# A change to a kernel

A Trainium2 kernel in raw Bass. Each change is traced through the code before it is run; then its result is given, and at the end why.

## The inputs

From the reference program:

~~~python
kernel_name = 'mk_gnn_preln_d2_gnn_r64_4edf25'
~~~

The reference program's inputs, by name, type and shape:

~~~text
x: float32 [100000, 64]
src: int32 [25000]
dst: int32 [25000]
edge_attr_32: float32 [25000, 32]
L0_gnn_W: float32 [64, 128]
L0_gnn_b: float32 [64]
L1_gnn_msg_w1: float32 [2, 96, 64]
L1_gnn_msg_b1: float32 [2, 64]
L1_gnn_msg_w2: float32 [2, 64, 64]
L1_gnn_msg_b2: float32 [2, 64]
L1_gnn_upd_w1: float32 [128, 64]
L1_gnn_upd_b1: float32 [64]
L1_gnn_upd_w2: float32 [64, 64]
L1_gnn_upd_b2: float32 [64]
~~~

## The kernel

This version passes the check below. Parts that the changes do not touch are left out, as marked.

~~~python
import concourse.bass as bass
from concourse import mybir
from collections import namedtuple
# ... lines 4 to 9 stand in the diff
def gnn_program(nc, x, src, dst, edge_attr, gnn_w, gnn_b, msg_w1, msg_b1, msg_w2, msg_b2,
                upd_w1, upd_b1, upd_w2, upd_b2, out):
    N, D = x.shape
    E = src.shape[0]
    DE = edge_attr.shape[1]
    P = 128
    G = 16
    CHUNK = P * G
    NFULL = N // CHUNK
    STEPS = NFULL + 1
    PREST = (N - NFULL * CHUNK) // G
    assert PREST * G + NFULL * CHUNK == N
    Q = 4
    T = STEPS * Q
    assert (T - Q) * P < E <= T * P
    EPAD = T * P
    TF = E // P
    EREST = E - TF * P
    H = T // 2
    UNROLL = 4
    assert STEPS % UNROLL == 1
    GD = G * D
    QD = Q * D
    NBLK = GD // P
    R1 = D + 1
    EPS = 1e-5
    SENT = 1 << 17
    x1_d = nc.dram_tensor("x1_scratch", (N + EPAD, D), FP32, kind="Internal").ap()
    agg_d = nc.dram_tensor("agg_scratch", (N + EPAD, D), FP32, kind="Internal").ap()
    ctx = ExitStack()
    with ctx:
        def sb(name, shape, dt=FP32):
            return ctx.enter_context(nc.sbuf_tensor(name, shape, dt))
        def pb(name, cols):
            return ctx.enter_context(nc.psum_tensor(name, [P, cols], FP32))
        def sem(name):
            return ctx.enter_context(nc.semaphore(name))
        def sems(name, n):
            return [sem(f"{name}{k}") for k in range(n)]
# ... lines 49 to 54 stand in the diff
        src_idx = sb("src_idx", [P, T], I32)
        end_idx = sb("end_idx", [P, T], I32)
        dst_f = sb("dst_f", [P, T])
        next_f = sb("next_f", [P, T])
        spare_f = sb("spare_f", [P, T])
        spare_i = sb("spare_i", [P, T], I32)
        dst_pair = sb("dst_pair", [P, T, 2])
        w_raw = sb("w_raw", [P, 2, P])
        w_bd = sb("w_bd", [P, 2, P])
        u1_bd = sb("u1_bd", [P, P])
        u2_bd = sb("u2_bd", [P, P])
        w1h = sb("w1h", [P, 2, P])
        w1e = sb("w1e", [P, Q, P])
# ... lines 68 to 72 left out
        b2sum = sb("b2sum", [D, P])
        b2u = sb("b2u", [1, Q, D])
# ... lines 75 to 90 stand in the diff
        stats = sb("stats", [P, 3, G + Q])
        stat = stats[:, :, 0:G]
        state = stats[:, :, G:G + Q]
        eps = sb("eps", [P, 1])
        cols = [sb(f"cols{k}", [P, Q, 2]) for k in range(2)]
# ... lines 96 to 101 left out
        hid = [sb(f"hid{k}", [P, Q * P]) for k in range(2)]
        psD = pb("psD", 512)
        psT = [pb(f"psT{k}", 512) for k in range(2)]
        psY = pb("psY", 1024)
        psE = pb("psE", 512)
        psR = pb("psR", 512)
        psH = pb("psH", 512)
# ... lines 109 to 115 stand in the diff
            with eng.Fori(1, turns + 1 - peel) as k:
                for u in range(UNROLL):
                    body(k * UNROLL + u, k, u)
            for k in range(turns + 1 - peel, turns):
                for u in range(UNROLL):
                    body(k * UNROLL + u, k, u)
            body(STEPS - 1, turns, 0)
        FILLED_ROWS = 3
        psP = [psD, psH]
        w_loaded = sem("w_loaded")
        rows_loaded = sem("rows_loaded")
        filled = sem("filled")
        pool_const = sem("pool_const")
        rows_conv = sem("rows_conv")
        idxT = sem("idxT")
# ... lines 131 to 136 stand in the diff
        agg_zeroed = sem("agg_zeroed")
        a_x = sems("a_x", UNROLL)
        a_gath = sems("a_gath", UNROLL)
        a_stored = sems("a_stored", UNROLL)
        a_scat = sems("a_scat", UNROLL)
        b_x = sems("b_x", UNROLL)
        b_agg = sems("b_agg", 2)
        b_gath = sems("b_gath", UNROLL)
        b_ea = sems("b_ea", UNROLL)
        b_scat = sems("b_scat", UNROLL)
        b_stored = sems("b_stored", UNROLL)
        def stage(prefix, names):
# ... lines 149 to 162 stand in the diff
            return t[bass.ds(i * CHUNK, CHUNK), :].rearrange("(p g) d -> p (g d)", p=P)
        def node_rest(t):
            return t[NFULL * CHUNK:N, :].rearrange("(p g) d -> p (g d)", p=PREST)
        @block.sync
        def _(sp):
            sp.wait_ge(filled, FILLED_ROWS)
            for k, (v, first) in enumerate(((src, 0), (dst, 0), (dst, 1))):
# ... lines 170 to 175 left out
                             v[first + H * P:first + full * P].rearrange("(q c) -> q c", c=P)
                             ).then_inc(rows_loaded, 16)
# ... lines 178 to 183 stand in the diff
                for half in range(2):
                    sp.dma_start(w_raw[lo:lo + D, half, lo:lo + D], gnn_w[:, half * D:(half + 1) * D]
                                 ).then_inc(w_loaded, 16)
                sp.dma_start(u1_bd[lo:lo + D, lo:lo + D], upd_w1[0:D, :]).then_inc(w_loaded, 16)
                sp.dma_start(u2_bd[lo:lo + D, lo:lo + D], upd_w2[:, :]).then_inc(w_loaded, 16)
                for layer in range(2):
                    sp.dma_start(w1h[lo:lo + D, a, layer * D:(layer + 1) * D], msg_w1[layer, 0:D, :]
                                 ).then_inc(w_loaded, 16)
                sp.dma_start(ub1c[lo:lo + D, :], upd_b1.rearrange("(f o) -> f o", o=1)).then_inc(w_loaded, 16)
                sp.dma_start(b2c[:, a:a + 1], msg_b2[a, :].rearrange("(f o) -> f o", o=1)
                             ).then_inc(w_loaded, 16)
            for q in range(Q):
                for layer in range(2):
                    sp.dma_start(w1e[q * DE:(q + 1) * DE, q, layer * D:(layer + 1) * D],
                                 msg_w1[layer, D:D + DE, :]).then_inc(w_loaded, 16)
# ... lines 199 to 206 stand in the diff
                else:
                    sp.dma_start(xin[u][:, :], node_chunk(t, i)).then_inc(landed[u], 16)
            def store_x(t, i, u, stored):
                if isinstance(i, int) and i == STEPS - 1:
                    sp.dma_start(node_rest(t), xin[u][0:PREST, :]).then_inc(stored[u], 16)
                else:
# ... lines 213 to 218 stand in the diff
                g1 = min(per, g0 + G)
# ... lines 220 to 239 stand in the diff
                if isinstance(i, int) and i == STEPS - 1:
                    e0 = i * Q * P
# ... lines 242 to 247 left out
                else:
                    sp.dma_start(ea[u][:, :].rearrange("p (q c) -> p q c", c=DE),
# ... lines 250 to 259 stand in the diff
                    sp.dma_start(agg[s][:, :], node_chunk(agg_d, i)).then_inc(b_agg[s], 16)
# ... lines 261 to 285 stand in the diff
                                           in1=xv, op0=ALU.mult, op1=ALU.add).then_inc(s.xc, 1)
        def norm_square(act, s, i, centered, squared):
            act.wait_ge(s.xc, i + 1)
            wait(act, s.ss, i)
            nc.scalar.activation(squared[:, :], centered[:, :], ACT.Square, scale=D ** -0.5).then_inc(s.sq, 1)
        def norm_var(dve, s, i, squared, st):
            dve.wait_ge(s.sq, i + 1)
            nc.vector.tensor_reduce(st[:, 1, :], squared[:, :].rearrange("p (g d) -> p g d", d=D), AX.X,
                                    ALU.add).then_inc(s.ss, 1)
        def norm_std(act, s, i, st):
            act.wait_ge(s.ss, i + 1)
            nc.scalar.activation(st[:, 1, :], st[:, 1, :], ACT.Sqrt, bias=eps[:, 0:1]).then_inc(s.std, 1)
        def norm_rstd(dve, s, i, st):
            dve.wait_ge(s.std, i + 1)
            nc.vector.reciprocal(st[:, 2, :], st[:, 1, :]).then_inc(s.rstd, 1)
        def norm_relu(dve, s, i, centered, st, to, done=None):
            n = st.shape[2]
            dve.wait_ge(s.rstd, i + 1)
            nc.vector.scalar_tensor_tensor(out=to[:, :].rearrange("p (g d) -> p g d", d=D),
                                           in0=centered[:, :].rearrange("p (g d) -> p g d", d=D), scalar=0.0,
                                           in1=st[:, 2, :].unsqueeze(2).to_broadcast([P, n, D]),
                                           op0=ALU.max, op1=ALU.mult).then_inc(done or s.h, 1)
        def transposes(to, of, n, done):
            for j in range(n):
                last = nc.tensor.transpose(to[:, j * P:(j + 1) * P], of[:, j * P:(j + 1) * P], ident[:, :])
            last.then_inc(done, 1)
        def dst_columns(i, b):
            return nc.vector.tensor_copy(cols[b][:, :, :], dst_pair[:, bass.ds(i * Q, Q), :])
        def dst_rows(pe, s, i, b):
            pe.wait_ge(s.cols, i + 1)
            wait(pe, s.same, i)
            for q in range(Q):
                last = nc.tensor.transpose(psD[:, q * P:(q + 1) * P], cols[b][:, q, 0:1].to_broadcast([P, P]),
                                           ident[:, :])
            last.then_inc(s.dstb, 1)
        def dst_compare(dve, s, i, b):
            dve.wait_ge(s.dstb, i + 1)
            wait(dve, s.run_pe, Q * (i - 1))
            nc.vector.tensor_tensor(
# ... lines 325 to 342 stand in the diff
            dve.wait_ge(s.run, (i + 1) * Q)
            nc.vector.tensor_scalar(rdeg[:, 0:Q], run[b][:, :, D], by, None, op).then_inc(s.deg, 1)
            dve.wait_ge(s.deg, i + 1)
            nc.vector.reciprocal(rdeg[:, Q:2 * Q], rdeg[:, 0:Q]).then_inc(s.rdeg, 1)
            dve.wait_ge(s.rdeg, i + 1)
            nc.vector.tensor_tensor(edge_rows[:, bass.ds(i * QD, QD)].rearrange("p (q d) -> p q d", d=D),
                                    run[b][:, :, 0:D], rdeg[:, Q:2 * Q].unsqueeze(2).to_broadcast([P, Q, D]),
                                    ALU.mult).then_inc(s.rows, 1)
        @block.gpsimd
        def _(pool):
# ... lines 353 to 359 stand in the diff
                                    fill=0.0, base=1 - P, channel_multiplier=1).then_inc(pool_const, 1)
            def gather(table, j, landed):
                wait(pool, landed[j % UNROLL], 16 * Q * (j // UNROLL))
# ... lines 363 to 367 left out
            def scatter(table, j, landed, op):
                wait(pool, landed[j % UNROLL], 16 * Q * (j // UNROLL))
                for t in range(j * Q, (j + 1) * Q):
                    nc.gpsimd.indirect_dma_start(
                        out=table, out_offset=bass.IndirectOffsetOnAxis(ap=end_idx[:, t:t + 1], axis=0),
                        in_=edge_rows[:, t * D:(t + 1) * D], in_offset=None, compute_op=op
                    ).then_inc(landed[j % UNROLL], 16)
            pool.wait_ge(idx_ready, 2)
# ... lines 376 to 384 stand in the diff
                pool.wait_ge(a_scat[u], 16 * Q * ((STEPS - 1 - u) // UNROLL + 1))
            for j in range(STEPS):
                gather(x1_d[:, :], j, b_gath)
# ... lines 388 to 394 stand in the diff
                nc.vector.memset(rows_i[k][:, :], pad).then_inc(filled, 1)
            for t, v in fills:
                nc.vector.memset(t[:], v).then_inc(filled, 1)
# ... lines 398 to 407 stand in the diff
            nc.vector.tensor_copy(src_idx[:, :], psH[:, 0:T]).then_inc(idx_ready, 1)
            dve.wait_ge(idxT, 2)
            nc.vector.tensor_copy(dst_f[:, :], psE[:, 0:T]).then_inc(prep, 1)
            nc.vector.tensor_copy(dst_pair[:, :, 0], psE[:, 0:T]).then_inc(prep, 1)
            dve.wait_ge(idxT, 3)
            nc.vector.tensor_copy(next_f[:, :], psR[:, 0:T]).then_inc(prep, 1)
            nc.vector.memset(dst_pair[:, 0:1, 1], -1.0).then_inc(prep, 1)
            dve.wait_ge(prep, 6)
            nc.vector.tensor_scalar(dst_pair[:, 1:T, 1], dst_f[:, 0:T - 1], sel[:, 0:1], sel[:, 1:2],
                                    ALU.mult, ALU.add).then_inc(prep, 1)
            dve.wait_ge(prep, 7)
            nc.vector.tensor_tensor(next_f[:, :], next_f[:, :], dst_f[:, :], ALU.not_equal).then_inc(prep, 1)
            nc.vector.tensor_tensor(dst_f[:, :], dst_f[:, :], spare_f[:, :], ALU.subtract).then_inc(prep, 1)
            dve.wait_ge(prep, 9)
# ... lines 422 to 432 stand in the diff
            nc.vector.tensor_copy(w2t[:, :], psT[1][0:D, 0:P]).then_inc(w_prep, 1)
            dve.wait_ge(w_pe, 2)
            nc.vector.tensor_copy(w2u[:, :], psY[:, 0:D]).then_inc(w_prep, 1)
            nc.vector.tensor_copy(b2u[:, :, :], psY[0:1, D:2 * D].unsqueeze(1).to_broadcast([1, Q, D])
                                  ).then_inc(w_prep, 1)
            def edge_view(i):
# ... lines 439 to 529 stand in the diff
                nc.scalar.copy(eaT[b][:, :], psE[:, QD:QD + P]).then_inc(be.eaT, 1)
                act.wait_ge(be.hid_pe, i + 1)
                wait(act, be.w, i - 1)
                nc.scalar.activation(hid[b][:, :], psH[:, :], ACT.Relu, bias=b1c[:, 0:1]).then_inc(be.hid, 1)
                act.wait_ge(be.w, i + 1)
# ... lines 535 to 547 stand in the diff
                    nc.scalar.activation(hid[half][:, :], psP[half][:, :], ACT.Relu, bias=ub1c[:, 0:1]
                                         ).then_inc((bd.r0, bd.r1)[half], 1)
# ... lines 550 to 556 stand in the diff
                    last = nc.tensor.transpose(to[:, a * H:(a + 1) * H], rows_f[k][:, a * P:(a + 1) * P],
                                               ident[0:H, 0:H])
                last.then_inc(idxT, 1)
            pe.wait_ge(w_loaded, 16 * W_DMAS)
# ... lines 561 to 612 stand in the diff
                    nc.tensor.matmul(psH[:, a * QD:(a + 1) * QD], w1h[:, a, :], hTe[b][:, :], start=a == 0,
                                     stop=False)
                pe.wait_ge(be.eaT, i + 1)
                for q in range(Q):
                    at = ((q % 2) * 2 + q // 2) * P
                    last = nc.tensor.matmul(psH[:, at:at + P], w1e[:, q, :], eaT[b][:, :], start=False,
# ... lines 619 to 623 left out
                for q in range(Q):
                    at = ((q % 2) * 2 + q // 2) * P
                    last = nc.tensor.matmul(psY[:, q * D:(q + 1) * D], hid[b][:, at:at + P], w2u[:, :],
# ... lines 627 to 630 left out
            def step_bd(i, k, u):
# ... lines 632 to 634 left out
                for half in range(2):
                    pe.wait_ge((bd.hT0, bd.hT1)[half], i + 1)
                    wait(pe, (bd.r0, bd.r1)[half], i)
                    nc.tensor.matmul(psP[half][:, :], u1_bd[:, :], hT[b][:, half * 512:(half + 1) * 512],
                                     start=True, stop=False)
                    for j in range(4):
                        at = half * 512 + j * P
# ... lines 642 to 648 stand in the diff
def kernel(**inputs):
    import numpy as _np
# ... lines 651 to 664 left out
~~~

## The check

Each version is built for the chip and then run in the instruction-level simulator with its race detector on. The run must end, and the outputs must be finite and agree with the reference within bounds. A version can fail by a data race, a semaphore race, a deadlock, NaN or inf, wrong values, a read of memory that it has not written, or a refusal by the build. The simulator fills memory that was never written with NaN and refuses most reads of bytes that still belong to an earlier tile. The race detector takes semaphore waits and drains, with what follows from them, as order. Queue order serves between TensorE's matmuls and transposes, except in the row-tile case below; on another engine it does not order a compute instruction's write after an earlier compute instruction's read, whatever the distance. It also counts as data races, when nothing orders them, two engines on one PSUM bank and 32-partition quadrant, reads included; two matmuls from different row tiles of one tiling mode into one bank and quadrant; and two Pool instructions in which different Q7 cores both read or both write the same 16 partitions, the cores being counted from each operand's start partition. A wait on an engine's compute instruction covers its earlier compute instructions. Most reads of SBUF or PSUM bytes last written under another tensor's name are refused, padding included.

## Change 1, to the kernel above

~~~diff
--- before.py
+++ after.py
@@ -4,6 +4,7 @@
 from contextlib import ExitStack
 FP32 = mybir.dt.float32
 I32 = mybir.dt.int32
+BF16 = mybir.dt.bfloat16
 ALU = mybir.AluOpType
 ACT = mybir.ActivationFunctionType
 AX = mybir.AxisListType
@@ -49,6 +50,7 @@
         ident = sb("ident", [P, P])
         zeros = sb("zeros", [P, GD])
         ones = sb("ones", [1, P])
+        ones3 = sb("ones3", [3, P], BF16)
         sel = sb("sel", [P, 2])
         rows_i = [sb(f"rows_i{k}", [H, 2 * P], I32) for k in range(3)]
         rows_f = [sb(f"rows_f{k}", [H, 2 * P]) for k in range(3)]
@@ -75,16 +77,23 @@
         b1c = sb("b1c", [P, 1])
         ub1c = sb("ub1c", [P, 1])
         brow = sb("brow", [1, 2, D])
-        gb = sb("gb", [1, NBLK, D])
-        ub2 = sb("ub2", [1, NBLK, D])
+        left = sb("left", [1, 2, D])
+        parts = sb("parts", [1, 2, 3, NBLK, D], BF16)
+        bias3 = sb("bias3", [3, 2, NBLK * D], BF16)
+        first_f = sb("first_f", [1, STEPS + 1])
+        bound_i = sb("bound_i", [1, STEPS], I32)
+        bound_f = sb("bound_f", [1, STEPS])
+        less = sb("less", [1, STEPS, STEPS])
+        need_f = sb("need_f", [1, 2, STEPS])
+        need = sb("need", [1, 2, STEPS], I32)
         edge_rows = sb("edge_rows", [P, T * D])
         xin = [sb(f"xin{k}", [P, GD]) for k in range(UNROLL)]
         agg = [sb(f"agg{k}", [P, GD]) for k in range(2)]
-        xc = sb("xc", [P, GD])
+        xc = [sb(f"xc{k}", [P, GD]) for k in range(2)]
         sq = sb("sq", [P, GD])
         h = [sb(f"h{k}", [P, GD]) for k in range(2)]
         hT = [sb(f"hT{k}", [P, GD]) for k in range(2)]
-        xce = sb("xce", [P, QD])
+        xce = [sb(f"xce{k}", [P, QD]) for k in range(2)]
         sqe = sb("sqe", [P, QD])
         he = [sb(f"he{k}", [P, QD]) for k in range(2)]
         hTe = [sb(f"hTe{k}", [P, QD]) for k in range(2)]
@@ -109,7 +118,9 @@
         def wait(eng, s, value):
             if not isinstance(value, int) or value > 0:
                 eng.wait_ge(s, value)
-        def steps(eng, body, peel=1):
+        def real(i):
+            return not isinstance(i, int) or 0 <= i < STEPS
+        def steps(eng, body, peel=2):
             turns = STEPS // UNROLL
             for u in range(UNROLL):
                 body(u, 0, u)
@@ -131,6 +142,12 @@
         prep = sem("prep")
         w_prep = sem("w_prep")
         w_pe = sem("w_pe")
+        bias_loaded = sem("bias_loaded")
+        bias_split = sem("bias_split")
+        bias_moved = sem("bias_moved")
+        need_ready = sem("need_ready")
+        x1_landed = sem("x1_landed")
+        agg_landed = sem("agg_landed")
         run_filled = sem("run_filled")
         idx_ready = sem("idx_ready")
         spare_zeroed = sem("spare_zeroed")
@@ -149,14 +166,14 @@
             return namedtuple(prefix, names)(*(sem(f"{prefix}_{n}") for n in names))
         LN = ["sum", "xc", "sq", "ss", "std", "rstd", "h"]
         SEG = ["cols", "dstb", "same", "msg", "run_pe", "run", "deg", "rdeg", "rows"]
-        ad = stage("ad", LN + ["tr0", "tr1", "hT0", "hT1", "y0", "y1", "x1"])
+        ad = stage("ad", LN + ["tr0", "tr1", "hT0", "hT1", "y0", "y1", "x1_0", "x1"])
         ae = stage("ae", LN + SEG + ["tr", "hT", "w"])
         bd = stage("bd", LN + ["tr0", "tr1", "hT0", "hT1", "p0", "p1", "r0", "r1", "y0", "y1", "out"])
         be = stage("be", LN + SEG + ["tr", "hT", "eatr", "eaT", "hid_pe", "hid", "w"])
-        fills = [(zeros, 0.0), (w_raw, 0.0), (u1_bd, 0.0), (u2_bd, 0.0), (w1h, 0.0), (w1e, 0.0), (ones, 1.0), (eps, EPS)]
+        fills = [(zeros, 0.0), (w_raw, 0.0), (u1_bd, 0.0), (u2_bd, 0.0), (w1h, 0.0), (w1e, 0.0), (ones, 1.0), (eps, EPS), (ones3, 1.0)]
         FILLED_ALL = FILLED_ROWS + len(fills)
         RUN_FILLED = 3
-        W_DMAS = 2 * (2 + 2 + 2 + 2) + 2 * Q + 5
+        W_DMAS = 2 * (2 + 2 + 2 + 2) + 2 * Q + 3
         SPARE_DMAS = -(-(EPAD // P) // G)
         block = ctx.enter_context(nc.Block())
         def node_chunk(t, i):
@@ -178,6 +195,13 @@
                 sp.dma_start(rows_i[k][full - H:full - H + 1, P:P + rest],
                              v[first + full * P:first + n].rearrange("(q c) -> q c", q=1)
                              ).then_inc(rows_loaded, 16)
+            sp.dma_start(brow[:, 0, :], gnn_b.rearrange("(o f) -> o f", o=1)).then_inc(bias_loaded, 16)
+            sp.dma_start(brow[:, 1, :], upd_b2.rearrange("(o f) -> o f", o=1)).then_inc(bias_loaded, 16)
+            sp.wait_ge(bias_split, 7)
+            for n in range(2):
+                for part in range(3):
+                    sp.dma_start(bias3[part:part + 1, n, :], parts[0:1, n, part, :, :].rearrange("p a d -> p (a d)")
+                                 ).then_inc(bias_moved, 16)
             sp.wait_ge(filled, FILLED_ALL)
             for a in range(2):
                 lo = a * D
@@ -199,8 +223,6 @@
             sp.dma_start(w2[:, :], msg_w2.rearrange("l f o -> (l f) o")).then_inc(w_loaded, 16)
             sp.dma_start(u1b[:, :], upd_w1[D:2 * D, :]).then_inc(w_loaded, 16)
             sp.dma_start(b1c[:, :], msg_b1.rearrange("l (f o) -> (l f) o", o=1)).then_inc(w_loaded, 16)
-            sp.dma_start(brow[:, 0, :], gnn_b.rearrange("(o f) -> o f", o=1)).then_inc(w_loaded, 16)
-            sp.dma_start(brow[:, 1, :], upd_b2.rearrange("(o f) -> o f", o=1)).then_inc(w_loaded, 16)
             def load_x(t, i, k, u, landed):
                 if isinstance(i, int) and i == STEPS - 1:
                     sp.dma_start(xin[u][0:PREST, :], node_rest(t)).then_inc(landed[u], 16)
@@ -213,6 +235,7 @@
                     sp.dma_start(node_chunk(t, i), xin[u][:, :]).then_inc(stored[u], 16)
             load_x(x, 0, 0, 0, a_x)
             load_x(x, 1, 0, 1, a_x)
+            load_x(x, 2, 0, 2, a_x)
             per = EPAD // P
             spare = x1_d[N:N + EPAD, :].rearrange("(p g) d -> p g d", p=P)
             for g0 in range(0, per, G):
@@ -220,20 +243,23 @@
                 sp.dma_start(spare[:, g0:g1, :], zeros[:, 0:(g1 - g0) * D].rearrange("p (g d) -> p g d", d=D)
                              ).then_inc(spare_zeroed, 16)
             def step_a(i, k, u):
-                v = (u + 2) % UNROLL
-                kv = k + (u + 2) // UNROLL
-                wait(sp, a_stored[v], kv * 16)
-                if not (isinstance(i, int) and i + 2 >= STEPS):
-                    load_x(x, i + 2 if not isinstance(i, int) or i + 2 < NFULL else STEPS - 1, kv, v, a_x)
+                v = (u + 3) % UNROLL
+                kv = k + (u + 3) // UNROLL
+                if real(i - 1):
+                    sp.wait_ge(a_stored[v], kv * 16)
+                    sp.sem_inc(x1_landed, 1)
+                if real(i + 3):
+                    load_x(x, i + 3, kv, v, a_x)
                 if isinstance(i, int) and i == STEPS - 1:
                     sp.dma_start(node_rest(agg_d), zeros[0:PREST, :]).then_inc(agg_zeroed, 16)
                 else:
                     sp.dma_start(node_chunk(agg_d, i), zeros[:, :]).then_inc(agg_zeroed, 16)
                 sp.wait_ge(ad.x1, i + 1)
                 store_x(x1_d, i, u, a_stored)
-            steps(sp, step_a, peel=2)
+            steps(sp, step_a)
+            sp.wait_ge(a_stored[(STEPS - 1) % UNROLL], 16 * ((STEPS - 1) // UNROLL + 1))
+            sp.sem_inc(x1_landed, 1)
             for u in range(UNROLL):
-                sp.wait_ge(a_stored[u], 16 * ((STEPS - 1 - u) // UNROLL + 1))
                 sp.wait_ge(a_scat[u], 16 * Q * ((STEPS - 1 - u) // UNROLL + 1))
             def step_ea(i, k, u):
                 wait(sp, be.eatr, i - UNROLL + 1)
@@ -250,10 +276,8 @@
                                  edge_attr[bass.ds(i * (Q * P), Q * P), :].rearrange("(q p) c -> p q c", p=P)
                                  ).then_inc(b_ea[u], 16)
             steps(sp, step_ea)
-            sp.wait_ge(agg_zeroed, 16 * STEPS)
-            for u in range(UNROLL):
-                sp.wait_ge(b_scat[u], 16 * Q * ((STEPS - 1 - u) // UNROLL + 1))
             def load_agg(i, s):
+                sp.wait_ge(agg_landed, sp.value_load(need[0:1, 1, bass.ds(i, 1)], min_val=1, max_val=STEPS))
                 if isinstance(i, int) and i == STEPS - 1:
                     sp.dma_start(agg[s][0:PREST, :], node_rest(agg_d)).then_inc(b_agg[s], 16)
                 else:
@@ -261,25 +285,27 @@
             load_x(x1_d, 0, 0, 0, b_x)
             load_agg(0, 0)
             load_x(x1_d, 1, 0, 1, b_x)
+            load_x(x1_d, 2, 0, 2, b_x)
             def step_b(i, k, u):
-                v = (u + 2) % UNROLL
-                kv = k + (u + 2) // UNROLL
+                v = (u + 3) % UNROLL
+                kv = k + (u + 3) // UNROLL
                 wait(sp, b_stored[v], kv * 16)
-                if not (isinstance(i, int) and i + 2 >= STEPS):
-                    load_x(x1_d, i + 2 if not isinstance(i, int) or i + 2 < NFULL else STEPS - 1, kv, v, b_x)
+                if real(i + 3):
+                    load_x(x1_d, i + 3, kv, v, b_x)
                 if not (isinstance(i, int) and i + 1 >= STEPS):
                     wait(sp, bd.p1, i)
                     load_agg(i + 1 if not isinstance(i, int) or i + 1 < NFULL else STEPS - 1, (u + 1) % 2)
                 sp.wait_ge(bd.out, i + 1)
                 store_x(out, i, u, b_stored)
-            steps(sp, step_b, peel=2)
+            steps(sp, step_b)
             for u in range(UNROLL):
                 sp.wait_ge(b_stored[u], 16 * ((STEPS - 1 - u) // UNROLL + 1))
-        def norm_sum(s, xv, st):
+        def norm_sum(dve, s, i, xv, st):
+            wait(dve, s.xc, i)
             nc.vector.tensor_reduce(st[:, 0, :], xv, AX.X, ALU.add).then_inc(s.sum, 1)
-        def norm_center(dve, s, i, xv, st, centered, free=None):
+        def norm_center(dve, s, i, xv, st, centered):
             n = xv.shape[1]
-            wait(dve, free or s.h, i)
+            wait(dve, s.h, i - 1)
             dve.wait_ge(s.sum, i + 1)
             nc.vector.scalar_tensor_tensor(out=centered[:, :].rearrange("p (g d) -> p g d", d=D),
                                            in0=st[:, 0, :].unsqueeze(2).to_broadcast([P, n, D]), scalar=-1.0 / D,
@@ -325,18 +351,18 @@
                 same[b][:, :, :, :],
                 psD[:, :].rearrange("p (q o e) -> p q o e", q=Q, o=1).to_broadcast([P, Q, 2, P]),
                 cols[b][:, :, :].unsqueeze(3).to_broadcast([P, Q, 2, P]), ALU.is_equal).then_inc(s.same, 1)
-        def dst_sums(pe, s, i, b):
+        def dst_sums(pe, s, i, b, tiles=range(Q)):
             pe.wait_ge(s.same, i + 1)
             pe.wait_ge(s.msg, i + 1)
-            for q in range(Q):
+            for q in tiles:
                 to = psR[:, q * R1:(q + 1) * R1]
                 before = run[b][:, q - 1, :] if q else run[1 - b][:, Q - 1, :]
                 wait(pe, s.run, i * Q + q)
                 nc.tensor.matmul(to, same[b][:, q, 0, :], msg[b][:, q, :], start=True, stop=False)
                 nc.tensor.matmul(to, same[b][:, q, 1, :], before, start=False, stop=True).then_inc(s.run_pe, 1)
-        def dst_sums_out(act, s, i, b):
+        def dst_sums_out(act, s, i, b, tiles):
             wait(act, s.rows, i - 1)
-            for q in range(Q):
+            for q in tiles:
                 act.wait_ge(s.run_pe, i * Q + q + 1)
                 nc.scalar.copy(run[b][:, q, :], psR[:, q * R1:(q + 1) * R1]).then_inc(s.run, 1)
         def dst_rows_out(dve, s, i, b, op, by):
@@ -353,7 +379,8 @@
             nc.gpsimd.memset(ident[:, :], 1.0).then_inc(pool_const, 1)
             nc.gpsimd.memset(sel[:, :], 1.0).then_inc(pool_const, 1)
             nc.gpsimd.iota(spare_i[:, :], [[P, T]], base=N, channel_multiplier=1).then_inc(pool_const, 1)
-            pool.wait_ge(pool_const, 3)
+            nc.gpsimd.iota(bound_i[:, :], [[CHUNK, STEPS]], base=0, channel_multiplier=0).then_inc(pool_const, 1)
+            pool.wait_ge(pool_const, 4)
             nc.gpsimd.affine_select(out=ident[:, :], in_=ident[:, :], pattern=[[-1, P]], compare_op=ALU.is_equal,
                                     fill=0.0, base=0, channel_multiplier=1).then_inc(pool_const, 1)
             nc.gpsimd.affine_select(out=sel[:, 0:1], in_=sel[:, 0:1], pattern=[[0, 1]], compare_op=ALU.is_equal,
@@ -376,9 +403,12 @@
             for j in range(STEPS):
                 gather(x[:, :], j, a_gath)
             pool.wait_ge(spare_zeroed, 16 * SPARE_DMAS)
-            for u in range(UNROLL):
-                pool.wait_ge(a_stored[u], 16 * ((STEPS - 1 - u) // UNROLL + 1))
+            pool.wait_ge(need_ready, 9)
             for j in range(STEPS):
+                if j % UNROLL == 0:
+                    last = min(j + UNROLL, STEPS) - 1
+                    pool.wait_ge(x1_landed, pool.value_load(need[0:1, 0, last:last + 1], min_val=1, max_val=STEPS))
+                    nc.gpsimd.nop(nofuse=True)
                 pool.wait_ge(ae.rows, j + 1)
                 scatter(x1_d[:, :], j, a_scat, ALU.add)
             for u in range(UNROLL):
@@ -388,7 +418,13 @@
             pool.wait_ge(agg_zeroed, 16 * STEPS)
             for j in range(STEPS):
                 pool.wait_ge(be.rows, j + 1)
+                if j >= UNROLL:
+                    pool.wait_ge(b_scat[j % UNROLL], 16 * Q * (j // UNROLL))
+                    pool.sem_inc(agg_landed, 1)
                 scatter(agg_d[:, :], j, b_scat, ALU.bypass)
+            for j in range(STEPS - UNROLL, STEPS):
+                pool.wait_ge(b_scat[j % UNROLL], 16 * Q * (j // UNROLL + 1))
+                pool.sem_inc(agg_landed, 1)
         @block.vector
         def _(dve):
             for k, pad in enumerate((0, SENT, SENT)):
@@ -398,10 +434,20 @@
             nc.vector.memset(run[1][:, :, :], 0.0).then_inc(run_filled, 1)
             for k in range(2):
                 nc.vector.memset(msg[k][:, :, D:R1], 1.0).then_inc(run_filled, 1)
+            dve.wait_ge(bias_loaded, 32)
+            for part in range(3):
+                wait(dve, bias_split, 3 * part)
+                nc.vector.tensor_copy(parts[:, :, part, :, :],
+                                      (left if part else brow)[:, :, :].unsqueeze(2).to_broadcast([1, 2, NBLK, D])
+                                      ).then_inc(bias_split, 1)
+                if part < 2:
+                    dve.wait_ge(bias_split, 3 * part + 1)
+                    nc.vector.tensor_tensor(left[:, :, :], (left if part else brow)[:, :, :],
+                                            parts[:, :, part, 0, :], ALU.subtract).then_inc(bias_split, 2)
             dve.wait_ge(rows_loaded, 16 * 9)
             for k in range(3):
                 nc.vector.tensor_copy(rows_f[k][:, :], rows_i[k][:, :]).then_inc(rows_conv, 1)
-            dve.wait_ge(pool_const, 5)
+            dve.wait_ge(pool_const, 6)
             nc.vector.tensor_copy(spare_f[:, :], spare_i[:, :]).then_inc(prep, 1)
             nc.vector.tensor_scalar(sel[:, 1:2], sel[:, 0:1], 1.0, None, ALU.subtract).then_inc(prep, 1)
             dve.wait_ge(idxT, 1)
@@ -422,11 +468,28 @@
             nc.vector.tensor_tensor(dst_f[:, :], dst_f[:, :], next_f[:, :], ALU.mult).then_inc(prep, 1)
             dve.wait_ge(prep, 10)
             nc.vector.tensor_tensor(end_idx[:, :], dst_f[:, :], spare_f[:, :], ALU.add).then_inc(idx_ready, 1)
+            nc.vector.tensor_copy(first_f[:, 0:STEPS], dst_pair[0:1, 0:T:Q, 0]).then_inc(need_ready, 1)
+            nc.vector.memset(first_f[:, STEPS:STEPS + 1], SENT).then_inc(need_ready, 1)
+            nc.vector.tensor_copy(bound_f[:, :], bound_i[:, :]).then_inc(need_ready, 1)
+            dve.wait_ge(need_ready, 3)
+            nc.vector.tensor_tensor(less[:, :, :], bound_f[:, :].unsqueeze(1).to_broadcast([1, STEPS, STEPS]),
+                                    first_f[:, 1:STEPS + 1].unsqueeze(2).to_broadcast([1, STEPS, STEPS]),
+                                    ALU.is_le).then_inc(need_ready, 1)
+            dve.wait_ge(need_ready, 4)
+            nc.vector.tensor_reduce(need_f[:, 0, :], less[:, :, :], AX.X, ALU.add).then_inc(need_ready, 1)
+            nc.vector.tensor_scalar(bound_f[:, :], bound_f[:, :], float(CHUNK), None, ALU.add
+                                    ).then_inc(need_ready, 1)
+            dve.wait_ge(need_ready, 6)
+            nc.vector.tensor_tensor(less[:, :, :], first_f[:, 0:STEPS].unsqueeze(1).to_broadcast([1, STEPS, STEPS]),
+                                    bound_f[:, :].unsqueeze(2).to_broadcast([1, STEPS, STEPS]),
+                                    ALU.is_lt).then_inc(need_ready, 1)
+            dve.wait_ge(need_ready, 7)
+            nc.vector.tensor_reduce(need_f[:, 1, :], less[:, :, :], AX.X, ALU.add).then_inc(need_ready, 1)
+            dve.wait_ge(need_ready, 8)
+            nc.vector.tensor_scalar(need[:, :, :], need_f[:, :, :], 1.0, None, ALU.max).then_inc(need_ready, 1)
             dve.wait_ge(w_loaded, 16 * W_DMAS)
             nc.vector.tensor_tensor(b2sum[:, :], b2c[:, 0:1].to_broadcast([D, P]), b2c[:, 1:2].to_broadcast([D, P]),
                                     ALU.add).then_inc(w_prep, 1)
-            nc.vector.tensor_copy(gb[:, :, :], brow[:, 0:1, :].to_broadcast([1, NBLK, D])).then_inc(w_prep, 1)
-            nc.vector.tensor_copy(ub2[:, :, :], brow[:, 1:2, :].to_broadcast([1, NBLK, D])).then_inc(w_prep, 1)
             dve.wait_ge(w_pe, 1)
             nc.vector.tensor_copy(w_bd[:, :, :], psT[0][:, 0:2 * P].rearrange("p (a c) -> p a c", a=2)
                                   ).then_inc(w_prep, 1)
@@ -439,91 +502,146 @@
                 return edge_rows[:, bass.ds(i * QD, QD)].rearrange("p (q d) -> p q d", d=D)
             def node_view(u):
                 return xin[u][:, :].rearrange("p (g d) -> p g d", d=D)
-            def finish_a(i, u):
-                dve.wait_ge(ad.y1, i + 1)
-                nc.vector.tensor_tensor(xin[u][:, :], psY[:, :], xin[u][:, :], ALU.add).then_inc(ad.x1, 1)
-                dst_rows_out(dve, ae, i, u % 2, ALU.max, 1.0)
+            def sums_a(i, k, u):
+                if real(i):
+                    dve.wait_ge(a_x[u], 16 * (k + 1))
+                    norm_sum(dve, ad, i, node_view(u), stat)
+                    dve.wait_ge(a_gath[u], 16 * Q * (k + 1))
+                    norm_sum(dve, ae, i, edge_view(i), state)
+            def center_a(i, u):
+                if real(i):
+                    norm_center(dve, ad, i, node_view(u), stat, xc[u % 2])
+                    norm_center(dve, ae, i, edge_view(i), state, xce[u % 2])
+            def columns(s, i, b):
+                if real(i):
+                    dst_columns(i, b).then_inc(s.cols, 1)
+            columns(ae, 0, 0)
+            sums_a(0, 0, 0)
+            center_a(0, 0)
+            sums_a(1, 0, 1)
             def step_a(i, k, u):
                 b = u % 2
-                dst_columns(i, b).then_inc(ae.cols, 1)
-                dve.wait_ge(a_x[u], 16 * (k + 1))
-                norm_sum(ad, node_view(u), stat)
-                dve.wait_ge(a_gath[u], 16 * Q * (k + 1))
-                norm_sum(ae, edge_view(i), state)
-                norm_center(dve, ad, i, node_view(u), stat, xc)
-                norm_center(dve, ae, i, edge_view(i), state, xce)
                 norm_var(dve, ad, i, sq, stat)
                 norm_var(dve, ae, i, sqe, state)
+                center_a(i + 1, (u + 1) % UNROLL)
                 dst_compare(dve, ae, i, b)
+                columns(ae, i + 1, 1 - b)
                 norm_rstd(dve, ae, i, stats)
                 wait(dve, ad.tr1, i - 1)
-                norm_relu(dve, ae, i, xc, stat, h[b], ad.h)
+                norm_relu(dve, ae, i, xc[b], stat, h[b], ad.h)
                 wait(dve, ae.tr, i - 1)
-                norm_relu(dve, ae, i, xce, state, he[b])
-                if not isinstance(i, int) or i:
-                    finish_a(i - 1, (u - 1) % UNROLL)
+                norm_relu(dve, ae, i, xce[b], state, he[b])
+                sums_a(i + 2, k + (u + 2) // UNROLL, (u + 2) % UNROLL)
+                if real(i - 2):
+                    dst_rows_out(dve, ae, i - 2, b, ALU.max, 1.0)
             steps(dve, step_a)
-            finish_a(STEPS - 1, 0)
+            dst_rows_out(dve, ae, STEPS - 2, 1, ALU.max, 1.0)
+            dst_rows_out(dve, ae, STEPS - 1, 0, ALU.max, 1.0)
+            def sums_be(i, k, u):
+                if real(i):
+                    dve.wait_ge(b_gath[u], 16 * Q * (k + 1))
+                    norm_sum(dve, be, i, edge_view(i), state)
+            def center_be(i, b):
+                if real(i):
+                    norm_center(dve, be, i, edge_view(i), state, xce[b])
+            columns(be, 0, 0)
+            sums_be(0, 0, 0)
+            center_be(0, 0)
+            sums_be(1, 0, 1)
             def step_be(i, k, u):
                 b = u % 2
-                dst_columns(i, b).then_inc(be.cols, 1)
-                dve.wait_ge(b_gath[u], 16 * Q * (k + 1))
-                norm_sum(be, edge_view(i), state)
-                norm_center(dve, be, i, edge_view(i), state, xce)
+                norm_var(dve, be, i, sqe, state)
+                center_be(i + 1, 1 - b)
+                norm_rstd(dve, be, i, state)
                 dst_compare(dve, be, i, b)
-                norm_var(dve, be, i, sqe, state)
-                norm_rstd(dve, be, i, state)
+                columns(be, i + 1, 1 - b)
                 wait(dve, be.tr, i - 1)
-                norm_relu(dve, be, i, xce, state, he[b])
-                if not isinstance(i, int) or i:
-                    dst_rows_out(dve, be, i - 1, 1 - b, ALU.add, 1e-8)
+                norm_relu(dve, be, i, xce[b], state, he[b])
+                sums_be(i + 2, k + (u + 2) // UNROLL, (u + 2) % UNROLL)
+                if real(i - 2):
+                    dst_rows_out(dve, be, i - 2, b, ALU.add, 1e-8)
             steps(dve, step_be)
+            dst_rows_out(dve, be, STEPS - 2, 1, ALU.add, 1e-8)
             dst_rows_out(dve, be, STEPS - 1, 0, ALU.add, 1e-8)
-            def finish_b(i, u):
-                dve.wait_ge(bd.y1, i + 1)
-                nc.vector.tensor_tensor(xin[u][:, :], psY[:, :], xin[u][:, :], ALU.add).then_inc(bd.out, 1)
+            def sums_bd(i, k, u):
+                if real(i):
+                    dve.wait_ge(b_x[u], 16 * (k + 1))
+                    norm_sum(dve, bd, i, node_view(u), stat)
+            def center_bd(i, u):
+                if real(i):
+                    norm_center(dve, bd, i, node_view(u), stat, xc[u % 2])
+            def finish_bd(i, u):
+                if real(i):
+                    dve.wait_ge(bd.y1, i + 1)
+                    nc.vector.tensor_tensor(xin[u][:, :], psY[:, :], xin[u][:, :], ALU.add).then_inc(bd.out, 1)
+            sums_bd(0, 0, 0)
+            center_bd(0, 0)
+            sums_bd(1, 0, 1)
             def step_bd(i, k, u):
-                dve.wait_ge(b_x[u], 16 * (k + 1))
-                norm_sum(bd, node_view(u), stat)
-                norm_center(dve, bd, i, node_view(u), stat, xc)
-                if not isinstance(i, int) or i:
-                    finish_b(i - 1, (u - 1) % UNROLL)
                 norm_var(dve, bd, i, sq, stat)
+                center_bd(i + 1, (u + 1) % UNROLL)
                 norm_rstd(dve, bd, i, stat)
                 wait(dve, bd.tr1, i - 1)
-                norm_relu(dve, bd, i, xc, stat, h[u % 2])
+                norm_relu(dve, bd, i, xc[u % 2], stat, h[u % 2])
+                sums_bd(i + 2, k + (u + 2) // UNROLL, (u + 2) % UNROLL)
+                finish_bd(i - 1, (u - 1) % UNROLL)
             steps(dve, step_bd)
-            finish_b(STEPS - 1, 0)
+            finish_bd(STEPS - 1, 0)
         @block.scalar
         def _(act):
-            def transposed_out(s, i, b):
-                for half in range(2):
-                    act.wait_ge((s.tr0, s.tr1)[half], i + 1)
-                    nc.scalar.copy(hT[b][:, half * 512:(half + 1) * 512], psT[half][:, :]
-                                   ).then_inc((s.hT0, s.hT1)[half], 1)
-            def step_a(i, k, u):
-                b = u % 2
-                norm_square(act, ad, i, xc, sq)
-                norm_square(act, ae, i, xce, sqe)
-                act.wait_ge(ad.ss, i + 1)
-                norm_std(act, ae, i, stats)
-                wait(act, ad.y1, i - 1)
-                transposed_out(ad, i, b)
-                act.wait_ge(ae.tr, i + 1)
-                wait(act, ae.w, i - 1)
-                nc.scalar.copy(hTe[b][:, :], psE[:, 0:QD]).then_inc(ae.hT, 1)
+            def node_square(s, i, b):
+                if real(i):
+                    norm_square(act, s, i, xc[b], sq)
+            def edge_square(s, i, b):
+                if real(i):
+                    norm_square(act, s, i, xce[b], sqe)
+            def transposed_out(s, i, b, half):
+                act.wait_ge((s.tr0, s.tr1)[half], i + 1)
+                nc.scalar.copy(hT[b][:, half * 512:(half + 1) * 512], psT[half][:, :]
+                               ).then_inc((s.hT0, s.hT1)[half], 1)
+            def x1_out(i, u, half):
+                if real(i):
+                    act.wait_ge((ad.y0, ad.y1)[half], i + 1)
+                    nc.scalar.copy(xin[u][:, half * 512:(half + 1) * 512], psY[:, half * 512:(half + 1) * 512]
+                                   ).then_inc((ad.x1_0, ad.x1)[half], 1)
+            def msg_a(i, b):
                 act.wait_ge(ae.w, i + 1)
                 wait(act, ae.run_pe, Q * (i - 1))
                 if isinstance(i, int) and i < 2:
                     act.wait_ge(run_filled, RUN_FILLED)
                 nc.scalar.copy(msg[b][:, :, 0:D], psH[:, 0:QD].rearrange("p (q d) -> p q d", d=D)
                                ).then_inc(ae.msg, 1)
-                dst_sums_out(act, ae, i, b)
+            node_square(ad, 0, 0)
+            edge_square(ae, 0, 0)
+            def step_a(i, k, u):
+                b = u % 2
+                act.wait_ge(ad.ss, i + 1)
+                norm_std(act, ae, i, stats)
+                node_square(ad, i + 1, 1 - b)
+                edge_square(ae, i + 1, 1 - b)
+                if real(i - 1):
+                    dst_sums_out(act, ae, i - 1, 1 - b, range(0, 2))
+                    x1_out(i - 1, (u - 1) % UNROLL, 0)
+                    dst_sums_out(act, ae, i - 1, 1 - b, range(2, Q))
+                    x1_out(i - 1, (u - 1) % UNROLL, 1)
+                wait(act, ad.y1, i - 1)
+                transposed_out(ad, i, b, 0)
+                act.wait_ge(ae.tr, i + 1)
+                wait(act, ae.w, i - 1)
+                nc.scalar.copy(hTe[b][:, :], psE[:, 0:QD]).then_inc(ae.hT, 1)
+                transposed_out(ad, i, b, 1)
+                msg_a(i, b)
             steps(act, step_a)
+            dst_sums_out(act, ae, STEPS - 1, 0, range(Q))
+            for half in range(2):
+                x1_out(STEPS - 1, 0, half)
+            edge_square(be, 0, 0)
             def step_be(i, k, u):
                 b = u % 2
-                norm_square(act, be, i, xce, sqe)
                 norm_std(act, be, i, state)
+                edge_square(be, i + 1, 1 - b)
+                if real(i - 1):
+                    dst_sums_out(act, be, i - 1, 1 - b, range(Q))
                 act.wait_ge(be.eatr, i + 1)
                 wait(act, be.hid_pe, i - 1)
                 nc.scalar.copy(hTe[b][:, :], psE[:, 0:QD]).then_inc(be.hT, 1)
@@ -535,13 +653,16 @@
                 wait(act, be.run_pe, Q * (i - 1))
                 nc.scalar.copy(msg[b][:, :, 0:D], psY[:, 0:QD].rearrange("p (q d) -> p q d", d=D)
                                ).then_inc(be.msg, 1)
-                dst_sums_out(act, be, i, b)
             steps(act, step_be)
+            dst_sums_out(act, be, STEPS - 1, 0, range(Q))
+            node_square(bd, 0, 0)
             def step_bd(i, k, u):
-                norm_square(act, bd, i, xc, sq)
+                b = u % 2
                 norm_std(act, bd, i, stat)
+                node_square(bd, i + 1, 1 - b)
                 wait(act, bd.p1, i - 1)
-                transposed_out(bd, i, u % 2)
+                for half in range(2):
+                    transposed_out(bd, i, b, half)
                 for half in range(2):
                     act.wait_ge((bd.p0, bd.p1)[half], i + 1)
                     wait(act, (bd.y0, bd.y1)[half], i)
@@ -550,7 +671,7 @@
             steps(act, step_bd)
         @block.tensor
         def _(pe):
-            pe.wait_ge(pool_const, 4)
+            pe.wait_ge(pool_const, 6)
             for k, to in enumerate((psH, psE, psR)):
                 pe.wait_ge(rows_conv, k + 1)
                 for a in range(2):
@@ -561,52 +682,58 @@
             for half in range(2):
                 nc.tensor.transpose(psT[0][:, half * P:(half + 1) * P], w_raw[:, half, :], ident[:, :])
             nc.tensor.transpose(psT[1][0:D, 0:P], w2[:, :], ident[:, :]).then_inc(w_pe, 1)
-            pe.wait_ge(w_prep, 5)
+            pe.wait_ge(w_prep, 3)
             nc.tensor.matmul(psY[:, 0:D], w2t[:, :], u1b[:, :], start=True, stop=True)
             nc.tensor.matmul(psY[:, D:2 * D], b2sum[:, :], u1b[:, :], start=True, stop=True).then_inc(w_pe, 1)
-            pe.wait_ge(w_prep, 7)
+            pe.wait_ge(w_prep, 5)
             pe.wait_ge(idx_ready, 2)
             def norm_transposes(s, i, b):
                 pe.wait_ge(s.h, i + 1)
                 for half in range(2):
                     wait(pe, (s.hT0, s.hT1)[half], i)
                     transposes(psT[half], h[b][:, half * 512:(half + 1) * 512], 4, (s.tr0, s.tr1)[half])
-            def by_nodes(s, i, sources, weights, bias, ready, done, read):
-                for half in range(2):
-                    wait(pe, read, i)
-                    nc.tensor.matmul(psY[:, half * 512:(half + 1) * 512], ones[0:1, :],
-                                     bias[0:1, :, :], start=True, stop=False)
-                    pe.wait_ge(ready[half], i + 1)
-                    for j in range(4):
-                        last = nc.tensor.matmul(psY[:, half * 512 + j * P:half * 512 + (j + 1) * P],
-                                                sources[half][:, j * P:(j + 1) * P], weights,
-                                                start=False, stop=j == 3)
-                    last.then_inc(done[half], 1)
+            def by_nodes(s, i, half, source, weights, bias, ready, done, read, add=None):
+                to = psY[:, half * 512:(half + 1) * 512]
+                wait(pe, read, i)
+                nc.tensor.matmul(to, ones3[:, :], bias3[:, bias, :], start=True, stop=False)
+                if add is not None:
+                    nc.tensor.matmul(to, ident[:, :], add[:, half * 512:(half + 1) * 512], start=False, stop=False)
+                pe.wait_ge(ready, i + 1)
+                for j in range(4):
+                    last = nc.tensor.matmul(to[:, j * P:(j + 1) * P], source[:, j * P:(j + 1) * P], weights,
+                                            start=False, stop=j == 3)
+                last.then_inc(done, 1)
+            pe.wait_ge(bias_moved, 16 * 6)
+            dst_rows(pe, ae, 0, 0)
             def step_a(i, k, u):
                 b = u % 2
-                dst_rows(pe, ae, i, b)
                 norm_transposes(ad, i, b)
                 pe.wait_ge(ae.h, i + 1)
                 wait(pe, ae.hT, i)
                 transposes(psE[:, 0:QD], he[b], 2, ae.tr)
-                by_nodes(ad, i, (hT[b][:, 0:512], hT[b][:, 512:1024]), w_bd[:, 0, :], gb, (ad.hT0, ad.hT1),
-                         (ad.y0, ad.y1), ad.x1)
+                if real(i + 1):
+                    dst_rows(pe, ae, i + 1, 1 - b)
                 pe.wait_ge(ae.hT, i + 1)
                 wait(pe, ae.msg, i)
                 for j in range(2):
                     last = nc.tensor.matmul(psH[:, j * P:(j + 1) * P], hTe[b][:, j * P:(j + 1) * P],
                                             w_bd[:, 1, :], start=True, stop=True)
                 last.then_inc(ae.w, 1)
-                dst_sums(pe, ae, i, b)
+                for half in range(2):
+                    by_nodes(ad, i, half, hT[b][:, half * 512:(half + 1) * 512], w_bd[:, 0, :], 0,
+                             (ad.hT0, ad.hT1)[half], (ad.y0, ad.y1)[half], (ad.x1_0, ad.x1)[half], xin[u])
+                    dst_sums(pe, ae, i, b, range(2 * half, 2 * half + 2))
             steps(pe, step_a)
+            dst_rows(pe, be, 0, 0)
             def step_be(i, k, u):
                 b = u % 2
-                dst_rows(pe, be, i, b)
                 pe.wait_ge(be.h, i + 1)
                 wait(pe, be.eaT, i)
                 transposes(psE[:, 0:QD], he[b], 2, be.tr)
                 pe.wait_ge(b_ea[u], 16 * (k + 1) if not (isinstance(i, int) and i == STEPS - 1) else 16 * (k + 2))
                 transposes(psE[:, QD:QD + P], ea[u], 1, be.eatr)
+                if real(i + 1):
+                    dst_rows(pe, be, i + 1, 1 - b)
                 pe.wait_ge(be.hT, i + 1)
                 wait(pe, be.hid, i)
                 for a in range(2):
@@ -642,7 +769,9 @@
                         last = nc.tensor.matmul(psP[half][:, j * P:(j + 1) * P], agg[b][:, at:at + P],
                                                 ident[:, :], start=False, stop=j == 3)
                     last.then_inc((bd.p0, bd.p1)[half], 1)
-                by_nodes(bd, i, hid, u2_bd[:, :], ub2, (bd.r0, bd.r1), (bd.y0, bd.y1), bd.out)
+                for half in range(2):
+                    by_nodes(bd, i, half, hid[half], u2_bd[:, :], 1, (bd.r0, bd.r1)[half],
+                             (bd.y0, bd.y1)[half], bd.out)
             steps(pe, step_bd)
 _INS = ['x', 'src', 'dst', 'edge_attr_32', 'L0_gnn_W', 'L0_gnn_b', 'L1_gnn_msg_w1', 'L1_gnn_msg_b1',
         'L1_gnn_msg_w2', 'L1_gnn_msg_b2', 'L1_gnn_upd_w1', 'L1_gnn_upd_b1', 'L1_gnn_upd_w2', 'L1_gnn_upd_b2']
~~~

### Trace

1. Hunks in order.
- BF16 is named; `ones3` is added.
- `gb` and `ub2` go. `left`, `parts`, `bias3`, `first_f`, `bound_i`, `bound_f`, `less`, `need_f` and `need` come. `xc` and `xce` are doubled.
- `steps` peels 2; `real` is added.
- New semaphores: bias_loaded/split/moved, need_ready, x1_landed, agg_landed, ad.x1_0. `W_DMAS` falls by 2.
- SP: bias loads and moves, loads three ahead, counts of landed x1 chunks, register waits before agg loads.
- norm_sum waits on `xc`; norm_center waits on `h` at i-1. dst_sums is split by tile.
- Pool: `bound_i`, register waits before x1 scatters, agg counts.
- DVE: bias split, need tables, reordered phases.
- ACT: x1 written from psY, sums out one step late.
- PE: bf16 bias matmul, residual added through `ident`, dst_rows one step early.

2. Bias split. DVE waits bias_loaded 32. bias_split goes copy 1, subtract +2 to 3, copy 4, subtract 6, copy 7; the waits are 1, 3, 4, 6, and SP waits 7. Every wait is met by one fixed sequence. The in-place subtract on `left` is elementwise. Six moves give 96 on bias_moved, and PE waits `16 * 6`. SP needs only DVE's fills and its own two bias loads before that, so there is no cycle. Three bf16 parts keep about 24 bits.

3. Bias matmul. K=3, both operands bf16, and `bias3[:, bias, :]` has NBLK*D columns. With two D-wide blocks per 128 columns (`lo = a * D`), D=64 and NBLK*D=512, one bank. `start=True` covers the whole bank, so the later adds meet set bits. `ones3` is in `fills` and so is counted in FILLED_ALL. The group's output stays fp32 PSUM.

4. Constants. Pool increments pool_const four times before its wait of 4, then two affine_selects make 6; DVE and PE wait 6. w_prep now counts b2sum 1, w_bd 2, w2t 3, w2u 4, b2u 5; PE waits 3 and 5. W_DMAS loses the two brow loads that moved. All agree.

5. Need tables. need_ready: two copies and a memset reach 3, less 4, reduce 5, bound 6, less 7, reduce 8, need 9; waits 3, 4, 6, 7, 8 protect each rewrite of `less` and `bound_f`. need[0][i] counts chunk starts ≤ the first dst of step i+1, with SENT for the last step. need[1][i] counts steps whose first dst is below (i+1)*CHUNK, at least 1. Both rest on sorted dst; the run-end scatter with bypass already needs one run per node.

6. x1_landed. At SP i=1, v=0 and kv=1: chunk 0 is seen, count 1. At i=STEPS-1 chunk STEPS-2 is seen, and the line after the loop adds the last: total STEPS, in order. Pool's register wait takes the need of the last step of its group of four, which covers the smaller ones. Could a scatter race a later x1 store? The rows it adds to lie in counted chunks; the spare rows wait on spare_zeroed. In the kept code scatters of four slots are already in flight together on one table, so the detector must see rows rather than the whole table. The A phase does not wait on scatters, so no cycle.

7. agg_landed. For j≥4 Pool waits b_scat of step j-4, then increments; four more follow at the end: total STEPS. SP's agg load waits at least 1, and Pool's first increment follows its `agg_zeroed` wait, so zeroing is ordered too. `need` is written before SP reads it: SP waited ad.x1, which descends from DVE's ad.h, issued after `need`; Pool waits need_ready 9.

8. xin in phase A. DVE sums and centers it, PE reads it in the `ident` matmul, ACT rewrites halves. ACT waits ad.y0 for half 0 and ad.y1 for half 1; y0 descends from hT0, tr0 and h, so DVE's reads are over. PE's half 1 read touches other bytes than ACT's half 0 write. SP's store waits ad.x1, after x1_0 on ACT; load i+3 waits store i-1. psY's halves are separate banks, and the next bias matmul waits x1_0 or x1 at i.

9. Statistics buffers. Sums of i+2 wait xc ≥ i+2, after center i+1. xc[b] for i+1 needs relu i-1: `wait(dve, s.h, i - 1)` called with i+1 gives h ≥ i. At the last trip no center runs; could the reciprocal overwrite st[:,2] while relu STEPS-2 still reads it? norm_rstd waits std ≥ STEPS; ACT's norm_std there follows its transposed_out (for the edge relu, its psE copy) of STEPS-2, which waited on PE transposes that waited on that relu. Closed in all three phases. st[:,1] is rewritten after relu waited rstd.

10. Deadlock in phase A. PE step i, dst_sums q=1, waits run ≥ 4i+1, copied in ACT step i+1 after squares of i+2. Those need DVE center i+2 in DVE step i+1, which needs sums i+2 at the end of DVE step i, hence load i+2, issued at SP step i-1 after store i-2. That store needs x1_out i-2 in ACT step i-1. Everything points backward. DVE step i's dst_rows_out(i-2) needs run copied in ACT step i-1. ACT's `rows` wait for i-1 is rows ≥ i-2, made in DVE step i-1. The tails use parity 1 for STEPS-2 and 0 for STEPS-1, correct as STEPS%4==1.

11. dst pipeline. PE dst_rows(i+1) waits cols i+2 and same i+1, both from DVE step i before relu. Columns i+1 overwrite cols[1-b], read by compare i-1: compare i waited dstb, after PE waited same ≥ i. same[b] waits run_pe Q*(i-1), PE step i-2. The be order gives the same chain, with preambles after DVE's final run waits. psR is alternated by run and run_pe, one tile at a time, so ACT and PE never share it at once.

12. Phase B. SP step i loads i+3 before waiting on agg; DVE step i+1 needs that load before finish_bd(i). SP needs bd.out only to i for the earlier store. At i=STEPS-4 the load is STEPS-1, static under peel 2: the Fori ends at i=STEPS-6, so i+3 stays a full chunk. load_agg waits on Pool scatters, which need be.rows, all made before DVE enters bd. No cycle. Phase changes of xce, sqe, run and psE are covered by DVE's last `deg` and `run` waits and ACT's order.

13. Open points: register use by value_load, and the increment of 2 on a compute semaphore. The Trainium skill says compute semaphores step by 1 in its key constraints, while it does not say a builder refuses 2. SBUF grows by about 10 KiB against a sum whose parts are partly left out; the visible ones appear well below the limit.

14. Forecast: no fault was found. The riskiest new access is the x1 scatter beside later x1 stores, closed by `pool.wait_ge(x1_landed, pool.value_load(...))` on in-order counts. A pass is expected, with some doubt over register waits.

Verdict before the run: it passes the check (chance of passing: 82 in 100).

### Result

The version passed the check.

## Why change 1 passed

A near version deadlocked:

~~~text
DeadlockException: Deadlock detected!
simulate(): machine quiescent with 41 timeline(s) still parked — deadlock:
  core 0 I-349: parked on SemWait { wait: SyncWait { sync_type: semaphore, id: 208, ant_name: Some("bd_out"), wait_mode: sem_ge_imm, wait_value: Some(1), wait_reg: None }, receive_overhead_ns: 0 }
  core 0 I-4561: parked on SemWait { wait: SyncWait { sync_type: semaphore, id: 138, ant_name: Some("b_x3"), wait_mode: sem_ge_imm, wait_value: Some(16), wait_reg: None }, receive_overhead_ns: 11 }
[cut]
~~~

From that version to this one:

~~~diff
--- before.py
+++ after.py
@@ -236,4 +236,5 @@
             load_x(x, 0, 0, 0, a_x)
             load_x(x, 1, 0, 1, a_x)
+            load_x(x, 2, 0, 2, a_x)
             per = EPAD // P
             spare = x1_d[N:N + EPAD, :].rearrange("(p g) d -> p g d", p=P)
@@ -243,11 +244,11 @@
                              ).then_inc(spare_zeroed, 16)
             def step_a(i, k, u):
-                v = (u + 2) % UNROLL
-                kv = k + (u + 2) // UNROLL
-                if kv if isinstance(kv, int) else True:
+                v = (u + 3) % UNROLL
+                kv = k + (u + 3) // UNROLL
+                if real(i - 1):
                     sp.wait_ge(a_stored[v], kv * 16)
                     sp.sem_inc(x1_landed, 1)
-                if not (isinstance(i, int) and i + 2 >= STEPS):
-                    load_x(x, i + 2 if not isinstance(i, int) or i + 2 < NFULL else STEPS - 1, kv, v, a_x)
+                if real(i + 3):
+                    load_x(x, i + 3, kv, v, a_x)
                 if isinstance(i, int) and i == STEPS - 1:
                     sp.dma_start(node_rest(agg_d), zeros[0:PREST, :]).then_inc(agg_zeroed, 16)
@@ -257,7 +258,6 @@
                 store_x(x1_d, i, u, a_stored)
             steps(sp, step_a)
-            for i in (STEPS - 2, STEPS - 1):
-                sp.wait_ge(a_stored[i % UNROLL], 16 * (i // UNROLL + 1))
-                sp.sem_inc(x1_landed, 1)
+            sp.wait_ge(a_stored[(STEPS - 1) % UNROLL], 16 * ((STEPS - 1) // UNROLL + 1))
+            sp.sem_inc(x1_landed, 1)
             for u in range(UNROLL):
                 sp.wait_ge(a_scat[u], 16 * Q * ((STEPS - 1 - u) // UNROLL + 1))
@@ -286,10 +286,11 @@
             load_agg(0, 0)
             load_x(x1_d, 1, 0, 1, b_x)
+            load_x(x1_d, 2, 0, 2, b_x)
             def step_b(i, k, u):
-                v = (u + 2) % UNROLL
-                kv = k + (u + 2) // UNROLL
+                v = (u + 3) % UNROLL
+                kv = k + (u + 3) // UNROLL
                 wait(sp, b_stored[v], kv * 16)
-                if not (isinstance(i, int) and i + 2 >= STEPS):
-                    load_x(x1_d, i + 2 if not isinstance(i, int) or i + 2 < NFULL else STEPS - 1, kv, v, b_x)
+                if real(i + 3):
+                    load_x(x1_d, i + 3, kv, v, b_x)
                 if not (isinstance(i, int) and i + 1 >= STEPS):
                     wait(sp, bd.p1, i)
~~~

The change makes DVE run further ahead, and phase B is where that could most easily lock up. In trip i+1, `step_bd` runs `sums_bd(i + 2, ...)` on its own index, so it sums chunk i+3, before `finish_bd(i - 1, ...)` finishes chunk i. The output of chunk i therefore needs the load of chunk i+3.

SP keeps this safe. `load_x(x1_d, 2, 0, 2, b_x)` preloads a third chunk, and `step_b` issues `load_x(x1_d, i + 3, kv, v, b_x)` before `sp.wait_ge(bd.out, i + 1)`. Chunk 3 is loaded in SP trip 0, before the first wait for an output.

The near version loaded only i+2. SP trip 0 loaded chunk 2 and then waited for `bd_out` at 1, which is I-349's parked wait. The load of chunk 3 stood in SP trip 1. DVE trip 1 waited for `b_x3` at 16, as I-4561 is parked, ahead of the `finish_bd(0)` that would have raised `bd_out`. Each waited on the other. The message prints values and not engines, but these are the values of those two lines in SP trip 0 and DVE trip 1. PE's `wait(pe, read, i)` in trip 1 also asks `bd_out` for 1, so I-349 being SP's wait is inferred; the cycle is the same either way.

The rule comes from the code: both engines take their waits in program order. Slot reuse stays safe through `wait(sp, b_stored[v], kv * 16)`, which puts the store of chunk i-1 before the load of chunk i+3.

The trace in hindsight. The forecast was right. Step 12 decided it: "DVE step i+1 needs that load before finish_bd(i)", with the load ahead of SP's output wait; the near run confirms that dependency.

Step 13 is unsupported in "SBUF grows by about 10 KiB". That roughly covers only the fixed-size tensors, 9,984 bytes net. The STEPS-sized ones add 4 + 28·STEPS + 4·STEPS² bytes, the square being `less`.

Step 5's sorted dst and step 6's "must see rows" were inferences; the run found no race or wrong value but does not prove either reading. The pass settles that the build and simulator accept the register waits and the increment of 2. The chip is not run.

To carry over. When a loop is re-pipelined so that a consumer reads chunk i+3 before finishing chunk i, check that the loading queue issues chunk i+3 before its own wait on the result of chunk i, starting with the preloads and trip 0.
